# A change to a kernel

A Trainium2 kernel in Tile for eight cores. Each change is traced through the code before it is run; then its result is given, and at the end why.

## The inputs

From the reference program:

~~~python
kernel_name = 'mk_xattn_ffn_d1_seqx_r4_ec5ece'
~~~

The reference program's inputs, by name, type and shape, before any split over the cores:

~~~text
x: bfloat16 [8, 512, 256]
ctx_1024: bfloat16 [8, 1601, 256]
L0_xattn_Wq: bfloat16 [256, 256]
L0_xattn_bq: bfloat16 [256]
L0_xattn_Wk: bfloat16 [256, 256]
L0_xattn_bk: bfloat16 [256]
L0_xattn_Wv: bfloat16 [256, 256]
L0_xattn_bv: bfloat16 [256]
L0_xattn_Wo: bfloat16 [256, 256]
L0_xattn_bo: bfloat16 [256]
L0_ffn_w_gate: bfloat16 [704, 256]
L0_ffn_w_up: bfloat16 [704, 256]
L0_ffn_w_down: bfloat16 [256, 704]
~~~

## The kernel

This version passes the check below.

~~~python
from contextlib import ExitStack
import concourse.bass as bass
from concourse import mybir
from concourse.masks import make_identity
F32 = mybir.dt.float32
BF = mybir.dt.bfloat16
I32 = mybir.dt.int32
ALU = mybir.AluOpType
ACTF = mybir.ActivationFunctionType
AX = mybir.AxisListType
ALL = ("core_a", "core_b", "hbm")
B, S, D, SK, H, HD, FI = 8, 512, 256, 1601, 16, 16, 704
NT = 13
HORD = (0, 2, 4, 6, 1, 3, 5, 7)
GROUPS = [list(range(8))]
BIG = float(2**22)
SHRINK = 1.0 + 2.0**-20
def input_shard_spec():
    return {
        "x": (ALL, None, None),
        "ctx_1024": (ALL, None, None),
        "L0_ffn_w_gate": (ALL, None),
        "L0_ffn_w_up": (ALL, None),
        "L0_ffn_w_down": (ALL, None),
    }
def kernel(tc, ins, outs):
    nc = tc.nc
    with tc.sbuf_pool(name="const", bufs=1) as cp, tc.sbuf_pool(
        name="work", bufs=3
    ) as wp, tc.sbuf_pool(name="single", bufs=1) as lp, tc.sbuf_pool(name="pt", bufs=5) as ptp, tc.psum_pool(
        name="psA", bufs=1
    ) as psA, tc.tile_pool(
        name="dr", bufs=1, space=bass.MemoryType.DRAM
    ) as dp:
        _kernel(tc, nc, ins, outs, cp, lp, wp, ptp, psA, dp)
def _kernel(tc, nc, ins, outs, cp, lp, wp, ptp, psA, dp):
    x_d, ctx_d, out_d = ins["x"], ins["ctx_1024"], outs[0]
    ET = mybir.EngineType
    every = {ET.PE, ET.Activation, ET.DVE, ET.Pool}
    es = ExitStack()
    es.enter_context(tc.manual_schedule(engines=every))
    V, A, G, T = nc.vector, nc.scalar, nc.gpsimd, nc.tensor
    xs = cp.tile([128, 4, D], BF, name="xs")
    xsrc = x_d[0].rearrange("(t p) d -> p t d", p=128)
    wnat = {k: cp.tile([128, 2, D], BF, name="n" + k) for k in ("Wq", "Wk", "Wv", "Wo")}
    cx = cp.tile([128, 12, D], BF, name="cx")
    cxl = cp.tile([65, D], BF, name="cxl")
    csrc = ctx_d[0, 0:1536].rearrange("(p t) d -> p t d", t=12)
    bcol = cp.tile([128, 4, 2], BF, name="bcol")
    bo_b = cp.tile([128, D], BF, name="bo_b")
    wsh = cp.tile([128, 3, 11, 16], BF, name="wsh")
    def wload(eng, k):
        eng.dma_start(out=wnat[k][:], in_=ins["L0_xattn_" + k][:, :].rearrange("(b p) d -> p b d", p=128))
    def bload(i, k):
        nc.sync.dma_start(
            out=bcol[:, i], in_=ins["L0_xattn_" + k][:].rearrange("(b p) -> p b", p=128), allow_slow_non_contiguous=True
        )
    nc.sync.dma_start(out=xs[:, 0:2], in_=xsrc[:, 0:2])
    wload(A, "Wk")
    nc.sync.dma_start(out=cx[:, 0:4], in_=csrc[:, 0:4])
    wload(nc.sync, "Wq")
    bload(0, "bq")
    bload(1, "bk")
    wload(nc.sync, "Wv")
    nc.sync.dma_start(out=cx[:, 4:8], in_=csrc[:, 4:8])
    nc.sync.dma_start(out=cx[:, 8:12], in_=csrc[:, 8:12])
    nc.sync.dma_start(out=cxl[:], in_=ctx_d[0, 1536:1601])
    nc.sync.dma_start(out=xs[:, 2:4], in_=xsrc[:, 2:4])
    for i, k in enumerate(("w_gate", "w_up", "w_down")):
        nc.sync.dma_start(
            out=wsh[:, i], in_=ins["L0_ffn_" + k][:, :].flatten().rearrange("(p n c) -> p n c", p=128, c=16)
        )
    wload(nc.sync, "Wo")
    bload(2, "bv")
    nc.sync.dma_start(out=bo_b[:], in_=ins["L0_xattn_bo"][:].unsqueeze(0).to_broadcast([128, D]))
    warm = cp.tile([128, 1], F32, name="warm")
    mhalf = cp.tile([128, 4], F32, name="mhalf")
    G.memset(mhalf[:], -0.5)
    pows = cp.tile([128, 2], F32, name="pows")
    G.memset(pows[:, 0:1], -0.5)
    G.memset(pows[:, 1:2], 0.5)
    A.activation(out=warm[:], in_=mhalf[:, 0:1], func=ACTF.Exp)
    ident = cp.tile([128, 128], BF, name="ident")
    make_identity(nc, ident[:])
    pi = cp.tile([128, 1], I32, name="pi")
    G.iota(pi[:], pattern=[[0, 1]], base=0, channel_multiplier=1)
    vaug = cp.tile([128, NT, H, HD + 1], BF, name="vaug")
    V.tensor_scalar(out=pi[:], in0=pi[:], scalar1=16, scalar2=4, op0=ALU.bitwise_and, op1=ALU.logical_shift_right)
    msk = cp.tile([128, 2], F32, name="msk")
    V.tensor_copy(out=msk[:, 1:2], in_=pi[:])
    V.tensor_scalar(out=msk[:, 0:1], in0=msk[:, 1:2], scalar1=-1.0, scalar2=1.0, op0=ALU.mult, op1=ALU.add)
    bcf = cp.tile([128, 2, 2], F32, name="bcf")
    bqm = cp.tile([128, 2, 2], F32, name="bqm")
    def rstd(mv, n):
        ve = wp.tile([128, 2], F32, name="ve", tag="ve")
        r = wp.tile([128, 2], F32, name="rs", tag="rs")
        G.tensor_scalar(out=ve[:, :n], in0=mv[:, :n, 1], scalar1=1e-5, scalar2=1.0, op0=ALU.add, op1=ALU.mult)
        G.tensor_tensor(out=r[:, :n], in0=ve[:, :n], in1=mhalf[:, :n], op=ALU.pow)
        return r
    xn = cp.tile([128, 4, D], BF, name="xn")
    def ln1(t0):
        st = wp.tile([128, 2, 6], F32, name="st", tag="st")
        mv = wp.tile([128, 2, 2], F32, name="mv", tag="mv")
        for t in range(2):
            V.bn_stats(out=st[:, t], in_=xs[:, t0 + t])
        for t in range(2):
            V.bn_aggr(out=mv[:, t], in_=st[:, t])
        r1 = rstd(mv, 2)
        yield
        for t in range(2):
            V.tensor_scalar(
                out=xn[:, t0 + t], in0=xs[:, t0 + t], scalar1=mv[:, t, 0:1], scalar2=r1[:, t : t + 1], op0=ALU.subtract, op1=ALU.mult
            )
    def act_copy(out, in_):
        A.activation(out=out, in_=in_, func=ACTF.Copy)
    def dve_copy(out, in_):
        V.tensor_copy(out=out, in_=in_)
    wT = {k: cp.tile([128, 2, D], BF, name="T" + k) for k in wnat}
    xnT = cp.tile([128, 2, S], BF, name="xnT")
    qz = cp.tile([128, 2, 2, S], BF, name="qz")
    cT = cp.tile([128, 2, SK], BF, name="cT")
    kT = cp.tile([128, 2, SK], BF, name="kT")
    mstack = ExitStack()
    mpool = None
    def m_tile(shape, dt, name):
        return mpool.tile(shape, dt, name=name, tag="m")
    def wtrans(k, pt, copy):
        ps = pt([128, 2, 256], BF, "wtp")
        for ki in range(2):
            for ob in range(2):
                T.transpose(out=ps[:, ki, ob * 128 : ob * 128 + 128], in_=wnat[k][:, ob, ki * 128 : ki * 128 + 128], identity=ident[:])
        copy(wT[k][:], ps[:])
    def xtrans(t0, pt, copy):
        ps = pt([128, 2, 256], BF, "xtp")
        for ki in range(2):
            for t in range(2):
                T.transpose(out=ps[:, ki, t * 128 : t * 128 + 128], in_=xn[:, t0 + t, ki * 128 : ki * 128 + 128], identity=ident[:])
        copy(xnT[:, :, t0 * 128 : t0 * 128 + 256], ps[:])
    def qproj(b, q0, pt, split):
        ps = pt([128, 256], F32, "qps")
        for ki in range(2):
            T.matmul(ps[:], lhsT=wT["Wq"][:, ki, b * 128 : b * 128 + 128], rhs=xnT[:, ki, q0 : q0 + 256], start=ki == 0, stop=ki == 1)
        V.tensor_scalar(out=qz[:, b, 0, q0 : q0 + 256], in0=ps[:], scalar1=bcf[:, 0, b : b + 1], scalar2=msk[:, 0:1], op0=ALU.add, op1=ALU.mult)
        if split:
            A.activation(out=qz[:, b, 1, q0 : q0 + 256], in_=ps[:], func=ACTF.Identity, scale=msk[:, 1:2], bias=bqm[:, b, 1:2])
        else:
            V.tensor_scalar(out=qz[:, b, 1, q0 : q0 + 256], in0=ps[:], scalar1=bcf[:, 0, b : b + 1], scalar2=msk[:, 1:2], op0=ALU.add, op1=ALU.mult)
    def ctrans(c, pt, copies):
        n = 512 if c < 3 else 65
        o = c * 512
        ps = pt([128, 2, 512], BF, "ctp")
        for ki in range(2):
            for j in range(4 if c < 3 else 1):
                src = cx[:, 4 * c + j] if c < 3 else cxl[:]
                m = 128 if c < 3 else 65
                T.transpose(out=ps[:, ki, j * 128 : j * 128 + m], in_=src[:, ki * 128 : ki * 128 + 128], identity=ident[:m, :m])
        if len(copies) == 1:
            copies[0](cT[:, :, o : o + n], ps[:, :, :n])
        else:
            for ki in range(2):
                copies[ki](cT[:, ki, o : o + n], ps[:, ki, :n])
    def kproj(c, b, pt, act):
        n = 512 if c < 3 else 65
        o = c * 512
        ps = pt([128, 512], F32, "kps")
        for ki in range(2):
            T.matmul(ps[:, :n], lhsT=wT["Wk"][:, ki, b * 128 : b * 128 + 128], rhs=cT[:, ki, o : o + n], start=ki == 0, stop=ki == 1)
        if act:
            A.activation(out=kT[:, b, o : o + n], in_=ps[:, :n], func=ACTF.Identity, bias=bcf[:, 1, b : b + 1])
        else:
            V.tensor_scalar(out=kT[:, b, o : o + n], in0=ps[:, :n], scalar1=bcf[:, 1, b : b + 1], scalar2=None, op0=ALU.add)
    def vproj(t0, pt, copy):
        nj, m = (2, 128) if t0 < 12 else (1, 65)
        ps = pt([128, 2, H, HD], F32, "vps")
        for j in range(nj):
            kk = (t0 + j) * 128
            for ki in range(2):
                T.matmul(ps[:m, j], lhsT=cT[:, ki, kk : kk + m], rhs=wT["Wv"][:, ki], start=ki == 0, stop=ki == 1)
        copy(vaug[:m, t0 : t0 + nj, :, :HD], ps[:m, :nj])
    with tc.psum_pool(name="psP", bufs=6) as psP:
        def p_tile(shape, dt, name):
            return psP.tile(shape, dt, name=name, tag="p")
        ln = ln1(0)
        next(ln)
        G.memset(vaug[:, :, :, HD : HD + 1], 1.0)
        wtrans("Wk", p_tile, act_copy)
        ctrans(0, p_tile, (act_copy, dve_copy))
        wtrans("Wq", p_tile, act_copy)
        for _ in ln:
            pass
        V.tensor_copy(out=bcf[:], in_=bcol[:, 0:2])
        V.tensor_tensor(out=bqm[:], in0=bcf[:, 0].unsqueeze(2).to_broadcast([128, 2, 2]), in1=msk[:].unsqueeze(1).to_broadcast([128, 2, 2]), op=ALU.mult)
        kproj(0, 0, p_tile, True)
        xtrans(0, p_tile, dve_copy)
        qproj(0, 0, p_tile, True)
        wtrans("Wv", p_tile, dve_copy)
    def quant_steps(src, dst, nb, floor, tag, wp=wp):
        P = 128
        am = wp.tile([P, nb], F32, name="am", tag="am" + tag)
        sc = wp.tile([P, nb], F32, name="sc", tag="sc" + tag)
        rs = wp.tile([P, nb], F32, name="rq", tag="rq" + tag)
        t = wp.tile([P, nb, 16], F32, name="qt", tag="qt" + tag)
        M = wp.tile([P, nb, 16], F32, name="qM", tag="qM" + tag)
        V.tensor_reduce(out=am[:], in_=src, axis=AX.X, op=ALU.max, apply_absolute_value=True)
        V.tensor_scalar(out=sc[:], in0=am[:], scalar1=1.0 / 6.0, scalar2=floor, op0=ALU.mult, op1=ALU.max)
        V.tensor_scalar(out=rs[:], in0=sc[:], scalar1=SHRINK, scalar2=None, op0=ALU.mult)
        yield
        V.reciprocal(out=rs[:], in_=rs[:])
        V.tensor_tensor(out=t[:], in0=src, in1=rs[:].unsqueeze(2).to_broadcast([P, nb, 16]), op=ALU.mult)
        yield
        V.tensor_scalar(out=M[:].bitcast(I32), in0=t[:].bitcast(I32), scalar1=0x7FFFFFFF, scalar2=None, op0=ALU.bitwise_and)
        V.tensor_scalar(out=M[:], in0=M[:], scalar1=1.0, scalar2=BIG, op0=ALU.max, op1=ALU.mult)
        G.tensor_tensor(out=t[:], in0=t[:], in1=M[:], op=ALU.add)
        G.tensor_tensor(out=t[:], in0=t[:], in1=M[:], op=ALU.subtract)
        G.tensor_tensor(out=dst, in0=t[:], in1=sc[:].unsqueeze(2).to_broadcast([P, nb, 16]), op=ALU.mult)
    def quant(*args):
        for _ in quant_steps(*args):
            pass
    gT = cp.tile([128, 2, 2, FI], BF, name="gT")
    dT = cp.tile([128, 6, D], BF, name="dT")
    gn = [cp.tile([128, 6, D], BF, name="gn%d" % k) for k in range(2)]
    dn = cp.tile([128, 2, FI], BF, name="dn")
    wq_s = cp.tile([128, 528], BF, name="wq_s")
    def weights_gather():
        wall = cp.tile([128, 8, 528], BF, name="wall")
        with tc.collective(replica_groups=GROUPS, shared_outs=[wall[:]], sems=1) as cc:
            inc = cc.remote_dma_broadcast_einops(wall[:], wq_s[:], remote_sem=cc.sems[0], repeat="R p f -> S p R f")
            cc.wait_inc(cc.sems[0], inc, acquire=[wall[:]])
        wd = dp.tile([3, 8, 128, 176], BF, name="wd")
        for k in range(3):
            nc.sync.dma_start(out=wd[k].rearrange("r p f -> p r f"), in_=wall[:, :, k * 176 : k * 176 + 176])
        wfl = wd[:].rearrange("k r p f -> k (r p f)")
        for k in range(2):
            gsrc = wfl[k].rearrange("(o d) -> o d", d=D)
            nc.sync.dma_start(out=gn[k][:, 0:5], in_=gsrc[0:640].rearrange("(t p) d -> p t d", p=128))
            nc.sync.dma_start(out=gn[k][0:64, 5], in_=gsrc[640:704])
        nc.sync.dma_start(out=dn[:], in_=wfl[2].rearrange("(b p i) -> p b i", b=2, p=128))
    def gtrans(k, ki, hh):
        ps = m_tile([128, 384], BF, "gtp")
        n = 384 if hh == 0 else 320
        for t in range(3):
            m = min(128, n - t * 128)
            T.transpose(out=ps[:, t * 128 : t * 128 + m], in_=gn[k][:m, 3 * hh + t, ki * 128 : ki * 128 + 128], identity=ident[:m, :m])
        V.tensor_copy(out=gT[:, ki, k, 384 * hh : 384 * hh + n], in_=ps[:, :n])
    def dtrans(hh):
        ps = m_tile([128, 2, D], BF, "dtp")
        for j in range(2):
            t = 2 * hh + j
            m = 128 if t < 5 else 64
            for b in range(2):
                T.transpose(out=ps[:m, j, b * 128 : b * 128 + 128], in_=dn[:, b, t * 128 : t * 128 + m], identity=ident[:])
        if hh < 2:
            V.tensor_copy(out=dT[:, 2 * hh : 2 * hh + 2], in_=ps[:])
        else:
            V.tensor_copy(out=dT[:, 4], in_=ps[:, 0])
            V.tensor_copy(out=dT[:64, 5], in_=ps[:64, 1])
    crow = cp.tile([128, D], F32, name="crow_sb")
    xr = cp.tile([128, 4, D], F32, name="xr")
    def const_row():
        ps = m_tile([128, D], F32, "crow")
        for ki in range(2):
            T.matmul(ps[:], lhsT=bcol[:, 2, ki : ki + 1].to_broadcast([128, 128]), rhs=wT["Wo"][:, ki], start=ki == 0, stop=ki == 1)
        V.tensor_tensor(out=crow[:], in0=ps[:], in1=bo_b[:], op=ALU.add)
        for t in range(4):
            G.tensor_tensor(out=xr[:, t], in0=xs[:, t], in1=crow[:], op=ALU.add)
    def rest():
        mt, dc = m_tile, dve_copy
        vproj(0, mt, dc)
        yield
        vproj(2, mt, dc)
        yield
        wqs = quant_steps(wsh[:].rearrange("p k n c -> p (k n) c"), wq_s[:].rearrange("p (n c) -> p n c", c=16), 33, 1e-12, "w", lp)
        for c in (1, 2, 3):
            ctrans(c, mt, (dc,))
            yield
            kproj(c, 0, mt, False)
            if c == 1:
                next(wqs)
            yield
            vproj(4 * c, mt, dc)
            if c == 1:
                next(wqs)
            yield
            if c < 3:
                vproj(4 * c + 2, mt, dc)
                if c == 1:
                    for _ in wqs:
                        pass
                    weights_gather()
                yield
        qproj(1, 0, mt, False)
        yield
        ln = ln1(2)
        next(ln)
        for c in range(4):
            kproj(c, 1, mt, False)
            if c == 2:
                for _ in ln:
                    pass
            yield
        xtrans(2, mt, dc)
        yield
        qproj(0, 256, mt, False)
        yield
        qproj(1, 256, mt, False)
        yield
        wtrans("Wo", mt, dc)
        yield
        const_row()
        yield
        for k in range(2):
            for ki in range(2):
                gtrans(k, ki, 0)
                yield
                gtrans(k, ki, 1)
                yield
        for hh in range(3):
            dtrans(hh)
            yield
    def gather(qt, y):
        ev = cp.tile([128, 8, D], BF, name="every%d" % qt)
        with tc.collective(replica_groups=GROUPS, shared_outs=[ev[:]], sems=1) as cc:
            inc = cc.remote_dma_broadcast_einops(ev[:], y[:], remote_sem=cc.sems[0], repeat="R p f -> S p R f")
            cc.wait_inc(cc.sems[0], inc, acquire=[ev[:]])
        nc.sync.dma_start(out=out_d[:, qt * 128 : qt * 128 + 128, :].rearrange("r p d -> p r d"), in_=ev[:])
    def ffn(qt, O, lag=5):
        def transp(src, o, n):
            ps = m_tile([128, n, 128], BF, "ftp")
            w = src.shape[1] - 128 * (n - 1)
            for i in range(n):
                m = 128 if i < n - 1 else w
                T.transpose(out=ps[:m, i], in_=src[:, i * 128 : i * 128 + m], identity=ident[:])
            if w == 128:
                V.tensor_copy(out=o, in_=ps[:])
            else:
                V.tensor_copy(out=o[:, : n - 1], in_=ps[:, : n - 1])
                V.tensor_copy(out=o[:w, n - 1], in_=ps[:w, n - 1])
        oT = wp.tile([128, 2, 128], BF, name="oT", tag="oT")
        transp(O, oT[:], 2)
        yield
        ps = m_tile([128, D], F32, "aps")
        for ki in range(2):
            T.matmul(ps[:], lhsT=oT[:, ki], rhs=wT["Wo"][:, ki], start=ki == 0, stop=ki == 1)
        x2 = wp.tile([128, D], F32, name="x2", tag="x2")
        V.tensor_tensor(out=x2[:], in0=ps[:], in1=xr[:, qt], op=ALU.add)
        st = wp.tile([128, 6], F32, name="st2", tag="st2")
        mv = wp.tile([128, 1, 2], F32, name="mv2", tag="mv2")
        V.bn_stats(out=st[:], in_=x2[:])
        V.bn_aggr(out=mv[:, 0], in_=st[:])
        r = rstd(mv, 1)
        yield
        xm = wp.tile([128, 16, 16], F32, name="xm", tag="xm")
        V.tensor_scalar(out=xm[:].rearrange("p a b -> p (a b)"), in0=x2[:], scalar1=mv[:, 0, 0:1], scalar2=r[:, 0:1], op0=ALU.subtract, op1=ALU.mult)
        xq = wp.tile([128, D], BF, name="xq", tag="xq")
        quant(xm[:], xq[:].rearrange("p (a b) -> p a b", b=16), 16, 1e-12, "x")
        for _ in range(4):
            yield
        xT = wp.tile([128, 2, 128], BF, name="xT", tag="xT")
        transp(xq, xT[:], 2)
        yield
        hq = wp.tile([128, FI], BF, name="hq", tag="hq")
        cw = FI // 4
        for o in (0, 2 * cw):
            g_s = wp.tile([128, 2 * cw], F32, name="g_s", tag="g_s")
            a_s = wp.tile([128, 2 * cw], F32, name="a_s", tag="a_s")
            for c in (0, cw):
                ps = m_tile([128, 2, 256], F32, "gu")
                for k in range(2):
                    for ki in range(2):
                        T.matmul(ps[:, k, :cw], lhsT=xT[:, ki], rhs=gT[:, ki, k, o + c : o + c + cw], start=ki == 0 and k == 0, stop=ki == 1, skip_group_check=True)
                V.tensor_copy(out=g_s[:, c : c + cw], in_=ps[:, 0, :cw])
                V.tensor_tensor(out=a_s[:, c : c + cw], in0=g_s[:, c : c + cw], in1=ps[:, 1, :cw], op=ALU.mult)
                yield
            h2 = wp.tile([128, 22, 16], F32, name="h2", tag="h2")
            A.activation(out=g_s[:], in_=g_s[:], func=ACTF.Tanh, scale=0.5)
            V.scalar_tensor_tensor(out=h2[:].rearrange("p a b -> p (a b)"), in0=g_s[:], scalar=1.0, in1=a_s[:], op0=ALU.add, op1=ALU.mult)
            quant(h2[:], hq[:, o : o + 2 * cw].rearrange("p (a b) -> p a b", b=16), 22, 2e-12, "h")
        for _ in range(lag):
            yield
        hT = wp.tile([128, 6, 128], BF, name="hT", tag="hT")
        transp(hq[:, 0:384], hT[:, 0:3], 3)
        yield
        transp(hq[:, 384:704], hT[:, 3:6], 3)
        yield
        ps = m_tile([128, D], F32, "dps")
        for t in range(6):
            m = 128 if t < 5 else 64
            T.matmul(ps[:], lhsT=hT[:m, t], rhs=dT[:m, t], start=t == 0, stop=t == 5)
        y = wp.tile([128, D], BF, name="y", tag="y")
        V.scalar_tensor_tensor(out=y[:], in0=ps[:], scalar=0.5, in1=x2[:], op0=ALU.mult, op1=ALU.add)
        gather(qt, y)
    def make_groups():
        out = []
        for ci, (q0, n) in enumerate(((0, 256), (256, 128), (384, 128))):
            per = 512 // n
            for b in range(2):
                banks = []
                for c in range(3):
                    for hs in (HORD[:4], HORD[4:]):
                        for t0 in range(4 * c, 4 * c + 4, per):
                            for h in hs:
                                banks.append([(h, t0 + j, j * n) for j in range(per)])
                gs = [(banks[i : i + 3], 128, 512) for i in range(0, len(banks), 3)]
                tl = [[(2 * k, 12, 0), (2 * k + 1, 12, n)] for k in range(4)]
                gs += [(tl[0:2], 65, 2 * n), (tl[2:4], 65, 2 * n)]
                for i, g in enumerate(gs):
                    out.append((ci, q0, n, b, i == 0, i == len(gs) - 1) + g)
        return out
    pools = ExitStack()
    psS = pools.enter_context(tc.psum_pool(name="psS", bufs=2))
    mpool = mstack.enter_context(tc.psum_pool(name="psM", bufs=1))
    groups = make_groups()
    pts = {}
    Os = {}
    acc = None
    def emit_qk(i):
        ci, q0, n, b, first, last, banks, rows, w = groups[i]
        sp = psS.tile([128, 3, 512], F32, name="S", tag="S")
        pt = ptp.tile([128, 3, 512], BF, name="P", tag="P")
        for bi, bank in enumerate(banks):
            for h, t, col in bank:
                r = 32 * (h // 2)
                T.matmul(
                    sp[:rows, bi, col : col + n],
                    lhsT=kT[r : r + 32, b, t * 128 : t * 128 + rows],
                    rhs=qz[r : r + 32, b, h % 2, q0 : q0 + n],
                    start=True,
                    stop=True,
                    tile_position=(r, 0),
                    skip_group_check=True,
                )
        nb = len(banks)
        A.activation(out=pt[:rows, :nb, :w], in_=sp[:rows, :nb, :w], func=ACTF.Exp, scale=0.25)
        pts[i] = pt
    def emit_av(i):
        nonlocal acc
        ci, q0, n, b, first, last, banks, rows, w = groups[i]
        nq = n // 128
        pt = pts.pop(i)
        if first:
            acc = psA.tile([128, nq, 8, HD + 1], F32, name="acc", tag="acc")
        st = first
        for bi, bank in enumerate(banks):
            for h, t, col in bank:
                for q in range(nq):
                    T.matmul(
                        acc[:, q, h],
                        lhsT=pt[:rows, bi, col + q * 128 : col + q * 128 + 128],
                        rhs=vaug[:rows, t, b * 8 + h],
                        start=st,
                        stop=t == 12,
                        skip_group_check=True,
                    )
                    st = False
        if last:
            if b == 0:
                Os[ci] = wp.tile([128, nq, D], BF, name="O", tag="O%d" % ci)
            rec = wp.tile([128, nq, 8], F32, name="rec", tag="rec%d" % nq)
            V.reciprocal(out=rec[:], in_=acc[:, :, :, HD])
            V.tensor_tensor(
                out=Os[ci][:, :, b * 128 : b * 128 + 128].rearrange("p q (h d) -> p q h d", d=HD),
                in0=acc[:, :, :, :HD],
                in1=rec[:].unsqueeze(3).to_broadcast([128, nq, 8, HD]),
                op=ALU.mult,
            )
            return b == 1
        return False
    def ffn_tail(qt, O):
        def bank(tag, shape=(128, 2, 256)):
            return psT.tile(list(shape), F32, name="t" + tag, tag=tag)
        A.activation(out=warm[:], in_=O[:, 128:129], func=ACTF.Silu)
        def transp(src, dst, tag, w):
            ps = bank(tag, (128, 2, 128))
            for i in range(2):
                wi = min(128, w - 128 * i)
                T.matmul(ps[:wi, i], lhsT=src[:, i * 128 : i * 128 + wi], rhs=ident[:], start=i == 0, stop=True, skip_group_check=True)
            return ps
        oT = lp.tile([128, 2, 128], BF, name="oTl")
        ps = transp(O, oT, "a", 256)
        V.tensor_copy(out=oT[:], in_=ps[:])
        ps = bank("b", (128, D))
        for ki in range(2):
            T.matmul(ps[:], lhsT=oT[:, ki], rhs=wT["Wo"][:, ki], start=ki == 0, stop=ki == 1)
        x2 = lp.tile([128, D], F32, name="x2l")
        V.tensor_tensor(out=x2[:], in0=ps[:], in1=xr[:, qt], op=ALU.add)
        st = lp.tile([128, 6], F32, name="stl")
        mv = lp.tile([128, 2], F32, name="mvl")
        V.bn_stats(out=st[:], in_=x2[:])
        V.bn_aggr(out=mv[:], in_=st[:])
        xc = lp.tile([128, 16, 16], F32, name="xc")
        V.tensor_scalar(out=xc[:].rearrange("p a b -> p (a b)"), in0=x2[:], scalar1=mv[:, 0:1], scalar2=None, op0=ALU.subtract)
        ve = lp.tile([128, 1], F32, name="vel")
        r = lp.tile([128, 2], F32, name="rl")
        G.tensor_scalar(out=ve[:], in0=mv[:, 1:2], scalar1=1e-5, scalar2=SHRINK * SHRINK, op0=ALU.add, op1=ALU.mult)
        G.tensor_tensor(out=r[:], in0=ve[:].to_broadcast([128, 2]), in1=pows[:], op=ALU.pow)
        def quant2(src, dst, nb, tag, late, r):
            am = lp.tile([128, nb], F32, name="am" + tag)
            sc = lp.tile([128, nb], F32, name="sc" + tag)
            rs = lp.tile([128, nb], F32, name="rq" + tag)
            t = lp.tile([128, nb, 16], F32, name="qt" + tag)
            M = lp.tile([128, nb, 16], F32, name="qM" + tag)
            full = [128, nb, 16]
            V.tensor_reduce(out=am[:], in_=src, axis=AX.X, op=ALU.max, apply_absolute_value=True)
            if r is None:
                V.tensor_scalar(out=sc[:], in0=am[:], scalar1=-1.0 / 6.0, scalar2=-1e-12, op0=ALU.mult, op1=ALU.min)
                V.tensor_scalar(out=rs[:], in0=sc[:], scalar1=-SHRINK, scalar2=None, op0=ALU.mult)
            else:
                V.tensor_scalar(out=am[:], in0=am[:], scalar1=-SHRINK / 6.0, scalar2=None, op0=ALU.mult)
                V.tensor_scalar(out=sc[:], in0=am[:], scalar1=r[:, 0:1], scalar2=-1e-12, op0=ALU.mult, op1=ALU.min)
                V.tensor_scalar(out=rs[:], in0=sc[:], scalar1=r[:, 1:2], scalar2=-1.0, op0=ALU.mult, op1=ALU.mult)
            V.reciprocal(out=rs[:], in_=rs[:])
            E = V if late else G
            E.tensor_tensor(out=t[:], in0=src, in1=rs[:].unsqueeze(2).to_broadcast(full), op=ALU.mult)
            A.activation(out=M[:], in_=t[:], func=ACTF.Abs, scale=BIG)
            yield
            V.scalar_tensor_tensor(out=t[:], in0=M[:], scalar=BIG, in1=t[:], op0=ALU.max, op1=ALU.add)
            V.scalar_tensor_tensor(out=t[:], in0=M[:], scalar=BIG, in1=t[:], op0=ALU.max, op1=ALU.subtract)
            E.tensor_tensor(out=dst, in0=t[:], in1=sc[:].unsqueeze(2).to_broadcast(full), op=ALU.mult)
        xq = lp.tile([128, D], BF, name="xql")
        for _ in quant2(xc[:], xq[:].rearrange("p (a b) -> p a b", b=16), 16, "xl", True, r):
            pass
        xT = lp.tile([128, 2, 128], BF, name="xTl")
        ps = transp(xq, xT, "c", 256)
        V.tensor_copy(out=xT[:], in_=ps[:])
        cws = (256, 256, 192)
        hs, hqs = [], []
        for c in range(3):
            o, cw = c * 256, cws[c]
            gu = bank("g%d" % c)
            for k in range(2):
                for ki in range(2):
                    T.matmul(gu[:, k, :cw], lhsT=xT[:, ki], rhs=gT[:, ki, k, o : o + cw], start=ki == 0 and k == 0, stop=ki == 1, skip_group_check=True)
            s = lp.tile([128, cw], F32, name="sl%d" % c)
            A.activation(out=s[:], in_=gu[:, 0, :cw], func=ACTF.Silu)
            h = lp.tile([128, cw // 16, 16], F32, name="hl%d" % c)
            V.tensor_tensor(out=h[:].rearrange("p a b -> p (a b)"), in0=s[:], in1=gu[:, 1, :cw], op=ALU.mult)
            hs.append(h)
            hqs.append(lp.tile([128, cw], BF, name="hql%d" % c))
        def hidden(c):
            g = quant2(hs[c][:], hqs[c][:].rearrange("p (a b) -> p a b", b=16), cws[c] // 16, "hl%d" % c, c == 2, None)
            next(g)
            return g
        dps = bank("d", (128, D))
        def down(c):
            hT = lp.tile([128, 2, 128], BF, name="hTl%d" % c)
            ps = transp(hqs[c], hT, "abc"[c], cws[c])
            if c < 2:
                act_copy(hT[:], ps[:])
            else:
                act_copy(hT[:, 0], ps[:, 0])
                V.tensor_copy(out=hT[:64, 1], in_=ps[:64, 1])
            for j in range(2):
                m = 128 if c < 2 or j == 0 else 64
                T.matmul(dps[:], lhsT=hT[:m, j], rhs=dT[:m, 2 * c + j], start=c == 0 and j == 0, stop=c == 2 and j == 1)
        g0 = hidden(0)
        g1 = hidden(1)
        for _ in g0:
            pass
        g2 = hidden(2)
        for _ in g1:
            pass
        down(0)
        for _ in g2:
            pass
        down(1)
        down(2)
        y = lp.tile([128, D], BF, name="yl")
        V.tensor_tensor(out=y[:], in0=dps[:], in1=x2[:], op=ALU.add)
        gather(qt, y)
    front, back = [], [rest()]
    def run_side(gens):
        while gens:
            try:
                next(gens[0])
                return
            except StopIteration:
                gens.pop(0)
    def delayed(n, gen):
        for _ in range(n):
            yield
        yield from gen
    emit_qk(0)
    emit_qk(1)
    run_side(back)
    run_side(back)
    queue = [0, 1]
    for i in range(2, len(groups) + 2):
        if i == 37:
            es.close()
            es.enter_context(tc.manual_schedule(engines={ET.PE, ET.Activation}))
        run_side(front)
        if i < len(groups):
            emit_qk(i)
            queue.append(i)
        k = 1 if len(queue) <= 3 else 2
        if queue and groups[queue[0]][4] and queue[0] > 0 and len(queue) == 3 and i < len(groups):
            k = 0
        for _ in range(k):
            if queue:
                j = queue.pop(0)
                if emit_av(j):
                    ci = groups[j][0]
                    if ci == 0:
                        front.append(ffn(0, Os[0][:, 0]))
                        back.append(delayed(7, ffn(1, Os[0][:, 1])))
                    elif ci == 1:
                        front.append(ffn(2, Os[1][:, 0], 4))
        run_side(back)
    while queue:
        emit_av(queue.pop(0))
    while front or back:
        run_side(front)
        run_side(back)
    es.close()
    mstack.close()
    pools.close()
    with tc.psum_pool(name="psT", bufs=1) as psT, tc.manual_schedule(engines={ET.PE, ET.Activation, ET.Pool}):
        ffn_tail(3, Os[2][:, 0])
~~~

## The check

Each version is built for the chip and then run in the instruction-level simulator with its race detector on. The run must end, and the outputs must be finite and agree with the reference within bounds. A version can fail by a data race, a semaphore race, a deadlock, NaN or inf, wrong values, a read of memory that it has not written, or a refusal by the build. The simulator fills memory that was never written with NaN and refuses most reads of bytes that still belong to an earlier tile. Tile gives a tile its slot at its first write; tiles of one tag take their slots in the order in which the code first writes them, while other ready work may be reordered; a deadlock over slots is found when the kernel is built.

## Change 1, to the kernel above

~~~diff
--- before.py
+++ after.py
@@ -145,38 +145,40 @@
             A.activation(out=qz[:, b, 1, q0 : q0 + 256], in_=ps[:], func=ACTF.Identity, scale=msk[:, 1:2], bias=bqm[:, b, 1:2])
         else:
             V.tensor_scalar(out=qz[:, b, 1, q0 : q0 + 256], in0=ps[:], scalar1=bcf[:, 0, b : b + 1], scalar2=msk[:, 1:2], op0=ALU.add, op1=ALU.mult)
-    def ctrans(c, pt, copies):
-        n = 512 if c < 3 else 65
-        o = c * 512
-        ps = pt([128, 2, 512], BF, "ctp")
-        for ki in range(2):
-            for j in range(4 if c < 3 else 1):
-                src = cx[:, 4 * c + j] if c < 3 else cxl[:]
-                m = 128 if c < 3 else 65
+    def ctrans(t0, pt, copies):
+        nj, m = (2, 128) if t0 < 12 else (1, 65)
+        n = (nj - 1) * 128 + m
+        ps = pt([128, 2, 256], BF, "ctp")
+        for ki in range(2):
+            for j in range(nj):
+                src = cx[:, t0 + j] if t0 < 12 else cxl[:]
                 T.transpose(out=ps[:, ki, j * 128 : j * 128 + m], in_=src[:, ki * 128 : ki * 128 + 128], identity=ident[:m, :m])
+        o = t0 * 128
         if len(copies) == 1:
             copies[0](cT[:, :, o : o + n], ps[:, :, :n])
         else:
             for ki in range(2):
                 copies[ki](cT[:, ki, o : o + n], ps[:, ki, :n])
-    def kproj(c, b, pt, act):
-        n = 512 if c < 3 else 65
-        o = c * 512
-        ps = pt([128, 512], F32, "kps")
+    def kproj(t0, b, pt, act):
+        n = 256 if t0 < 12 else 65
+        o = t0 * 128
+        ps = pt([128, 256], F32, "kps")
         for ki in range(2):
             T.matmul(ps[:, :n], lhsT=wT["Wk"][:, ki, b * 128 : b * 128 + 128], rhs=cT[:, ki, o : o + n], start=ki == 0, stop=ki == 1)
         if act:
             A.activation(out=kT[:, b, o : o + n], in_=ps[:, :n], func=ACTF.Identity, bias=bcf[:, 1, b : b + 1])
         else:
             V.tensor_scalar(out=kT[:, b, o : o + n], in0=ps[:, :n], scalar1=bcf[:, 1, b : b + 1], scalar2=None, op0=ALU.add)
-    def vproj(t0, pt, copy):
+    def vproj(t0, b, pt, copy):
         nj, m = (2, 128) if t0 < 12 else (1, 65)
-        ps = pt([128, 2, H, HD], F32, "vps")
+        ps = pt([128, 2, 8, HD], F32, "vps")
         for j in range(nj):
             kk = (t0 + j) * 128
             for ki in range(2):
-                T.matmul(ps[:m, j], lhsT=cT[:, ki, kk : kk + m], rhs=wT["Wv"][:, ki], start=ki == 0, stop=ki == 1)
-        copy(vaug[:m, t0 : t0 + nj, :, :HD], ps[:m, :nj])
+                T.matmul(
+                    ps[:m, j], lhsT=cT[:, ki, kk : kk + m], rhs=wT["Wv"][:, ki, b * 128 : b * 128 + 128], start=ki == 0 and j == 0, stop=ki == 1, skip_group_check=True
+                )
+        copy(vaug[:m, t0 : t0 + nj, b * 8 : b * 8 + 8, :HD], ps[:m, :nj])
     with tc.psum_pool(name="psP", bufs=6) as psP:
         def p_tile(shape, dt, name):
             return psP.tile(shape, dt, name=name, tag="p")
@@ -184,13 +186,15 @@
         next(ln)
         G.memset(vaug[:, :, :, HD : HD + 1], 1.0)
         wtrans("Wk", p_tile, act_copy)
-        ctrans(0, p_tile, (act_copy, dve_copy))
+        ctrans(0, p_tile, (act_copy,))
+        ctrans(2, p_tile, (dve_copy,))
         wtrans("Wq", p_tile, act_copy)
         for _ in ln:
             pass
         V.tensor_copy(out=bcf[:], in_=bcol[:, 0:2])
         V.tensor_tensor(out=bqm[:], in0=bcf[:, 0].unsqueeze(2).to_broadcast([128, 2, 2]), in1=msk[:].unsqueeze(1).to_broadcast([128, 2, 2]), op=ALU.mult)
         kproj(0, 0, p_tile, True)
+        kproj(2, 0, p_tile, True)
         xtrans(0, p_tile, dve_copy)
         qproj(0, 0, p_tile, True)
         wtrans("Wv", p_tile, dve_copy)
@@ -265,57 +269,50 @@
             G.tensor_tensor(out=xr[:, t], in0=xs[:, t], in1=crow[:], op=ALU.add)
     def rest():
         mt, dc = m_tile, dve_copy
-        vproj(0, mt, dc)
-        yield
-        vproj(2, mt, dc)
-        yield
         wqs = quant_steps(wsh[:].rearrange("p k n c -> p (k n) c"), wq_s[:].rearrange("p (n c) -> p n c", c=16), 33, 1e-12, "w", lp)
-        for c in (1, 2, 3):
-            ctrans(c, mt, (dc,))
-            yield
-            kproj(c, 0, mt, False)
-            if c == 1:
-                next(wqs)
-            yield
-            vproj(4 * c, mt, dc)
-            if c == 1:
-                next(wqs)
-            yield
-            if c < 3:
-                vproj(4 * c + 2, mt, dc)
-                if c == 1:
-                    for _ in wqs:
-                        pass
-                    weights_gather()
-                yield
-        qproj(1, 0, mt, False)
-        yield
         ln = ln1(2)
-        next(ln)
-        for c in range(4):
-            kproj(c, 1, mt, False)
-            if c == 2:
-                for _ in ln:
-                    pass
-            yield
-        xtrans(2, mt, dc)
-        yield
-        qproj(0, 256, mt, False)
-        yield
-        qproj(1, 256, mt, False)
-        yield
-        wtrans("Wo", mt, dc)
-        yield
-        const_row()
-        yield
-        for k in range(2):
-            for ki in range(2):
-                gtrans(k, ki, 0)
-                yield
-                gtrans(k, ki, 1)
-                yield
-        for hh in range(3):
-            dtrans(hh)
+        stages = [
+            lambda: vproj(0, 0, mt, dc),
+            lambda: vproj(2, 0, mt, dc),
+            lambda: ctrans(4, mt, (dc,)),
+            lambda: ctrans(6, mt, (dc,)),
+            lambda: kproj(4, 0, mt, False),
+            lambda: (kproj(6, 0, mt, False), next(wqs)),
+            lambda: (vproj(4, 0, mt, dc), next(wqs)),
+            lambda: (vproj(6, 0, mt, dc), next(wqs, None)),
+            lambda: (ctrans(8, mt, (dc,)), weights_gather()),
+            lambda: ctrans(10, mt, (dc,)),
+            lambda: kproj(8, 0, mt, False),
+            lambda: kproj(10, 0, mt, False),
+            lambda: vproj(8, 0, mt, dc),
+            lambda: vproj(10, 0, mt, dc),
+            lambda: (ctrans(12, mt, (dc,)), next(ln)),
+            lambda: kproj(12, 0, mt, False),
+            lambda: (vproj(12, 0, mt, dc), next(ln, None)),
+            lambda: qproj(1, 0, mt, False),
+            lambda: kproj(0, 1, mt, False),
+            lambda: kproj(2, 1, mt, False),
+            lambda: vproj(0, 1, mt, dc),
+            lambda: vproj(2, 1, mt, dc),
+            lambda: kproj(4, 1, mt, False),
+            lambda: kproj(6, 1, mt, False),
+            lambda: vproj(4, 1, mt, dc),
+            lambda: vproj(6, 1, mt, dc),
+            lambda: kproj(8, 1, mt, False),
+            lambda: kproj(10, 1, mt, False),
+            lambda: vproj(8, 1, mt, dc),
+            lambda: vproj(10, 1, mt, dc),
+            lambda: (kproj(12, 1, mt, False), vproj(12, 1, mt, dc)),
+            lambda: xtrans(2, mt, dc),
+            lambda: qproj(0, 256, mt, False),
+            lambda: qproj(1, 256, mt, False),
+            lambda: wtrans("Wo", mt, dc),
+            lambda: const_row(),
+        ]
+        stages += [(lambda k=k, ki=ki, hh=hh: gtrans(k, ki, hh)) for k in range(2) for ki in range(2) for hh in range(2)]
+        stages += [(lambda hh=hh: dtrans(hh)) for hh in range(3)]
+        for f in stages:
+            f()
             yield
     def gather(qt, y):
         ev = cp.tile([128, 8, D], BF, name="every%d" % qt)
@@ -386,6 +383,8 @@
         for t in range(6):
             m = 128 if t < 5 else 64
             T.matmul(ps[:], lhsT=hT[:m, t], rhs=dT[:m, t], start=t == 0, stop=t == 5)
+            if t == 2:
+                yield
         y = wp.tile([128, D], BF, name="y", tag="y")
         V.scalar_tensor_tensor(out=y[:], in0=ps[:], scalar=0.5, in1=x2[:], op0=ALU.mult, op1=ALU.add)
         gather(qt, y)
@@ -575,20 +574,18 @@
                 return
             except StopIteration:
                 gens.pop(0)
-    def delayed(n, gen):
-        for _ in range(n):
-            yield
-        yield from gen
     emit_qk(0)
     emit_qk(1)
-    run_side(back)
-    run_side(back)
+    for _ in range(3):
+        run_side(back)
     queue = [0, 1]
     for i in range(2, len(groups) + 2):
         if i == 37:
             es.close()
             es.enter_context(tc.manual_schedule(engines={ET.PE, ET.Activation}))
-        run_side(front)
+        short = i < len(groups) and groups[i][8] < 512
+        if not (short and groups[i][5]):
+            run_side(front)
         if i < len(groups):
             emit_qk(i)
             queue.append(i)
@@ -602,10 +599,11 @@
                     ci = groups[j][0]
                     if ci == 0:
                         front.append(ffn(0, Os[0][:, 0]))
-                        back.append(delayed(7, ffn(1, Os[0][:, 1])))
+                        back.append(ffn(1, Os[0][:, 1]))
                     elif ci == 1:
                         front.append(ffn(2, Os[1][:, 0], 4))
-        run_side(back)
+        if not (short and not groups[i][5]):
+            run_side(back)
     while queue:
         emit_av(queue.pop(0))
     while front or back:
~~~

### Trace

1. The diff, hunk by hunk.
   - `ctrans`, `kproj` and `vproj` now take a tile index `t0` and handle 256 keys. `vproj` also takes `b`, writes `ps [128, 2, 8, HD]`, and sets `start=ki == 0 and j == 0`. Buffers touched: cT, kT, vaug, and PSUM tags "p" and "m".
   - The prologue calls `ctrans` and `kproj` for 0 and 2.
   - `rest` becomes a list of stages, one per yield.
   - `ffn` gains `if t == 2: yield` inside the loop that accumulates `dps` (tag "m").
   - The driver runs three back steps before the loop, drops `delayed`, and skips front or back at `short` groups.

2. `ctrans`, shapes. For t0=12, n = 0+65 and o=1536, so cT[:, :, 1536:1601] ends exactly at SK. For t0=10, cT gets 1280:1536. The `ps` tile is 1 KiB. The 65-wide transpose is odd, and the Trainium skill's PSUM page says the half-word after the last element is zeroed. That is column 65, inside the same ki block and never copied. Nothing is lost.

3. `vproj`, accumulation flags. Does j=1 add to stale data? The start at j=0, ki=0 clears the bits of the whole 2 KiB bank over the written quadrants, by the same page. So j=1, ki=0 finds its columns clear and overwrites, and ki=1 adds. The t0=12 case has j=0 only. The output is 128 columns, matching `rhs=wT["Wv"][:, ki, b * 128 : b * 128 + 128]`.

4. Group numbering. For ci=0 each b has 48 banks, so 16 groups plus 2 tails; the groups are 0..35. For ci=1 and ci=2 each b has 24 banks, so 8 groups plus 2 tails. ci=1 is 36..55 and ci=2 is 56..75. `w` is 512 except for the tails with n=128 (256), so `short` holds at 44, 45, 54, 55, 64, 65, 74, 75. The back side is skipped at the even ones, the front side at the odd ones.

5. Are kT and vaug written before they are read? Three steps before the loop run stages 0..2; before `emit_qk(i)` stages 0..i are done.
   - QK 5 needs kproj(4,0), stage 4. QK 10 first reads t=8, stage 10. QK 12 reads t=10, stage 11. QK 16 needs stage 15.
   - QK 18 needs `qproj(1, 0)`, stage 17, and kproj(0,1), stage 18. QK 19 needs stage 19. QK 34 needs stage 30. QK 36 needs qproj(0,256), stage 32.
   - AV(j) runs in trip j+2. AV 10 in trip 12 needs stage 12. The k=0 rule holds group 18 until trip 21, which runs 18 and 19 and needs stages 20 and 21. AV 34 in trip 36 needs stage 30.
   All of these are met, several with no slack.

6. `wqs` and `ln`. `quant_steps` has two yields, and stages 5, 6, 7 drive it to its end, so `wq_s` is complete in the code before `weights_gather()` in stage 8. `ln1(2)` ends at stage 16, before xtrans at 31.

7. PSUM space. psA takes 1 bank, psS 2 × 3 and psM 1, together 8. Prologue: psP 6 plus psA 1. It fits, with `mpool` at `bufs=1`.

8. The new yield in `ffn`. `ps = m_tile([128, D], F32, "dps")` receives matmuls t=0..2, then control leaves with t=3..5 and the `scalar_tensor_tensor` read still to come. Can another "m" tile be written meanwhile? That depends on which step the other side is at. The ffn steps are:
   - #1 oT, #2 aps, #3–#6 without PSUM, #7 xT;
   - #8–#11 the four `gu` tiles;
   - #12–#16 the lag of 5;
   - #17 and #18 hT, #19 opens dps, #20 closes it.

9. Front clock. AV 35 runs in trip 37 and appends ffn(0), so #1 is in trip 38. #7 falls in trip 44, 45 is skipped, #8 in 46, #11 in 49, #16 in 54, 55 is skipped, #17 in 56, #18 in 57, #19 in 58, #20 in 59.

10. Back clock. `rest` has 36+8+3 = 47 stages, 0..46. Trip 43 runs 44; trip 44 is skipped; 45 runs 45; 46 runs 46. Trip 47 meets StopIteration and starts ffn(1) #1. #7 falls in trip 53, 54 is skipped, #8 in 55, #9 in 56, #10 in 57, #11 in 58. The gT and dT reads of ffn(0) (trips 46 on, and 58) follow gtrans and dtrans, so those are ordered.

11. Trip 58, then. The front issues dps matmuls t=0..2. In the same trip, `run_side(back)` runs ffn(1) #11, which does `ps = m_tile([128, 2, 256], F32, "gu")` and its matmuls. Only in trip 59 does the front issue dps t=3..5. The gu tile needs the only "m" slot, which dps holds until its last accessor. That accessor depends on PE matmuls written after gu's matmuls.

12. Could the PE run t=3..5 first? From trip 37 the schedule is `tc.manual_schedule(engines={ET.PE, ET.Activation})`, which by its name leaves the PE in written order. The body of `manual_schedule` is not printed. Under that order gu's first matmul waits for a release that sits behind it on the same queue: a cycle.

13. A second place. Back ffn(1) reaches #16 in trip 63, 64 is skipped, and #19 opens dps in trip 67. Front ffn(2) starts in trip 59 after ffn(0) ends, reaches #6 in 64, skips 65, #7 in 66, #8 in 67, and #9 (a gu) in 68, before the back closes dps. The same cycle appears again.

14. Weighing. The re-tiling, the flags and the stage order all close. The accumulator held over a yield in a one-slot pool does not: trip 58 puts another "m" tile between its halves on every schedule that keeps PE order. A slot deadlock found at build is expected first. The remaining doubt is whether the PE order is really fixed.

Verdict before the run: it deadlocks (chance of passing: 13 in 100).

### Result

The version deadlocked.

~~~text
concourse.bass_interp.DeadlockException: Deadlock detected!
Tile gu_2029 (needed by I-2030, InstMatmult from kernel.py::367) is waiting for a slot of tag 'm' of pool 'psM' (bufs=1); all of that tag's slots are held by dps_2010.
If the tiles on a line above must be live at the same time, raise bufs= for their tag or give some of them another tag.
Core 0, ins I-2031, InstMatmult from kernel.py::367 deadlocked waiting for instruction I-2030, InstMatmult from kernel.py::367 to start in instruction I-2031
Core 0, ins I-2032, InstMatmult from kernel.py::367 deadlocked waiting for instruction I-2031, InstMatmult from kernel.py::367 to start in instruction I-2032
Core 0, ins I-2034, InstTensorCopy from kernel.py::368 deadlocked waiting for instruction I-2031, InstMatmult from kernel.py::367 to complete in instruction I-2034
Core 0, ins I-2034, InstTensorCopy from kernel.py::368 deadlocked waiting for instruction I-2033, InstMatmult from kernel.py::367 to complete in instruction I-2034
Core 0, ins I-2035, InstTensorTensor from kernel.py::369 deadlocked waiting for instruction I-2034, InstTensorCopy from kernel.py::368 to complete in instruction I-2035
Core 0, ins I-2035, InstTensorTensor from kernel.py::369 deadlocked waiting for instruction I-2033, InstMatmult from kernel.py::367 to complete in instruction I-2035
Core 0, ins I-2036, InstMatmult from kernel.py::385 deadlocked waiting for instruction I-2033, InstMatmult from kernel.py::367 to start in instruction I-2036
Core 0, ins I-2037, InstMatmult from kernel.py::385 deadlocked waiting for instruction I-2036, In
~~~

## Trying a fix

Step 11 of the trace found this fault: gu_2029, needed by I-2030, waits for tag 'm' of pool 'psM' (bufs=1), held by dps_2010. The second collision is in step 13. The `t == 2` yield is the fault; without it every "m" tile is read within its step.

~~~diff
--- before.py
+++ after.py
@@ -384,6 +384,4 @@
             m = 128 if t < 5 else 64
             T.matmul(ps[:], lhsT=hT[:m, t], rhs=dT[:m, t], start=t == 0, stop=t == 5)
-            if t == 2:
-                yield
         y = wp.tile([128, D], BF, name="y", tag="y")
         V.scalar_tensor_tensor(out=y[:], in0=ps[:], scalar=0.5, in1=x2[:], op0=ALU.mult, op1=ALU.add)
~~~

All six dps matmuls and their read are now written before control leaves `ffn`, so no gu tile comes between. An ffn has 19 steps: ffn(0) ends in trip 58, ffn(2) starts there, and ffn(1) ends in trip 67. At most two are open, below the three "work" buffers. PSUM stays at 8 banks, and the stage deadlines do not move. The remaining risk is a race or slot wait that the build failure hid. Chance of passing: 90 in 100.

The patched version passed the check.

The run confirms that the closed split of `dps` ends the deadlock and that no fault behind it fails the check; the patched version was not run on a chip. It does not test the site of step 13 alone. The patch cures the fault and adds no wait. It gives up the change's split of the down projection into two steps; the rest of the change stays. A second slot for tag "m" would not fit beside the other pools, since psA, psS and psM already take all eight banks. The step count given with the patch holds for `ffn(0)` and `ffn(1)`; `ffn(2)` is called with a lag of 4 and has 18 steps, which leaves at most two open as stated.

## Why change 1 failed

The rule, from the message and the code: with one slot and the PE in written order, no other tile of the tag may get its first write on the PE between a tile's first write and its last PE access. Before the change all six `dps` matmuls and the `scalar_tensor_tensor` that reads them stood between the last yield of `ffn` and its end, so neither generator could put an "m" tile among them.

On a chip. The build stops while the instructions are being ordered, so no program exists and nothing reaches a chip.

The trace in hindsight. Step 11 decided it, on the clocks of steps 9 and 10, and the recount agrees with those.

Step 12 rested on the name of `tc.manual_schedule`, whose body is not printed. The result settles that doubt: I-2036, a `dps` matmul, waits for I-2033, a `gu` matmul, to start.

Step 13's second site, `ffn(1)` opening `dps` in trip 67 before `ffn(2)`'s `gu` in trip 68, was not reached. The patched version does not have it, since `ffn` no longer yields inside the accumulation. Its passing result also leaves the closed steps on flags, stage order and space uncontradicted.

To carry over. When a yield is added inside a matmul accumulation, list each tile of the same tag that the other generators write before the resume. With `bufs=1` and PE in written order, one such tile whose first write is on the PE is a deadlock.
